# A change to a kernel

A Trainium2 kernel in Tile for eight cores. Each change is traced through the code before it is run; then its result is given, and at the end why.

## The inputs

From the reference program:

~~~python
kernel_name = 'mk_perceiver_d1_seqx_r2_e246e9'
~~~

The reference program's inputs, by name, type and shape, before any split over the cores:

~~~text
x: bfloat16 [8, 64, 512]
ctx_1024: bfloat16 [8, 1601, 512]
L0_xattn_Wq: bfloat16 [512, 512]
L0_xattn_bq: bfloat16 [512]
L0_xattn_Wk: bfloat16 [512, 512]
L0_xattn_bk: bfloat16 [512]
L0_xattn_Wv: bfloat16 [512, 512]
L0_xattn_bv: bfloat16 [512]
L0_xattn_Wo: bfloat16 [512, 512]
L0_xattn_bo: bfloat16 [512]
L0_attn_Wk: bfloat16 [512, 64]
L0_attn_Wv: bfloat16 [512, 64]
L0_attn_Wq: bfloat16 [8, 512, 64]
L0_attn_Wp: bfloat16 [512, 512]
L0_attn_bp: bfloat16 [512]
L0_ffn_rW: bfloat16 [512, 8]
L0_ffn_rb: bfloat16 [8]
L0_ffn_W1: bfloat16 [8, 512, 2048]
L0_ffn_b1: bfloat16 [8, 2048]
L0_ffn_W2: bfloat16 [8, 2048, 512]
L0_ffn_b2: bfloat16 [8, 512]
L0_ffn_sW1: bfloat16 [2, 512, 2048]
L0_ffn_sb1: bfloat16 [2, 2048]
L0_ffn_sW2: bfloat16 [2, 2048, 512]
L0_ffn_sb2: bfloat16 [2, 512]
~~~

## The kernel

This version passes the check below.

~~~python
import concourse.bass as bass
from concourse import mybir
from concourse.masks import make_identity
F32 = mybir.dt.float32
BF = mybir.dt.bfloat16
ACT = mybir.ActivationFunctionType
ALU = mybir.AluOpType
AX = mybir.AxisListType
CORES = ("core_a", "core_b", "hbm")
PAIR4 = ("core_b", "hbm")
E = 512
NKV = 1601
NT = 13
NEG = -1.0e30
EPS = 1e-5
def input_shard_spec():
    return {
        "x": (CORES, None, None),
        "ctx_1024": (CORES, None, None),
        "L0_ffn_W1": (CORES, None, None),
        "L0_ffn_b1": (CORES, None),
        "L0_ffn_W2": (CORES, None, None),
        "L0_ffn_b2": (CORES, None),
        "L0_ffn_sW1": ("core_a", None, PAIR4),
        "L0_ffn_sb1": ("core_a", PAIR4),
        "L0_ffn_sW2": ("core_a", PAIR4, None),
        "L0_ffn_sb2": ("core_a", None),
    }
def kv_rows(i):
    return 128 if i < 12 else 65
def kernel(tc, ins, outs):
    nc = tc.nc
    out = outs[0]
    g = ins
    pid = nc.vector.partition_id()
    nc.scalar.preload_act_table_set("natural_log_exp_and_others")
    with (
        tc.sbuf_pool(name="const", bufs=1) as cp,
        tc.sbuf_pool(name="wts", bufs=1) as wp,
    ):
        ident = cp.tile([128, 128], BF, name="ident")
        make_identity(nc, ident[:])
        ones = cp.tile([1, 128], BF, name="ones")
        nc.gpsimd.memset(ones[:], 1.0)
        eps = cp.tile([64, 1], F32, name="eps")
        nc.gpsimd.memset(eps[:], EPS)
        x_sb = cp.tile([64, E], BF, name="x_sb")
        ctx = wp.tile([128, NT, E], BF, name="ctx")
        body = g["ctx_1024"][0, 0:1536, :].rearrange("(p n) e -> p n e", n=12)
        def load_nat(name, eng):
            t = wp.tile([128, 4, E], BF, name="nat_" + name)
            eng.dma_start(out=t[:], in_=g[name][:, :].rearrange("(o p) e -> p o e", p=128))
            return t
        nc.scalar.dma_start(out=x_sb[:], in_=g["x"][0, :, :])
        wk = load_nat("L0_xattn_Wk", nc.sync)
        nc.scalar.dma_start(out=ctx[:, 0:2, :], in_=body[:, 0:2, :])
        nc.sync.dma_start(out=ctx[:, 2:4, :], in_=body[:, 2:4, :])
        wq = load_nat("L0_xattn_Wq", nc.scalar)
        wv = load_nat("L0_xattn_Wv", nc.sync)
        for a in range(4, 12, 4):
            nc.sync.dma_start(out=ctx[:, a : a + 4, :], in_=body[:, a : a + 4, :])
        nc.sync.dma_start(out=ctx[0:65, 12, :], in_=g["ctx_1024"][0, 1536:NKV, :])
        wo = load_nat("L0_xattn_Wo", nc.sync)
        def bcast(name, ap, n):
            t = cp.tile([n, E], BF, name=name)
            nc.gpsimd.dma_start(out=t[:], in_=ap.partition_broadcast(n))
            return t
        def row(name, ap):
            t = cp.tile([1, E], BF, name=name)
            nc.gpsimd.dma_start(out=t[:], in_=ap)
            return t
        def cols(name, ap, n):
            t = cp.tile([128, n], BF, name=name)
            nc.gpsimd.dma_start(out=t[:], in_=ap.rearrange("(o p) -> p o", p=128))
            f = cp.tile([128, n], F32, name=name + "f")
            nc.gpsimd.tensor_copy(f[:], t[:])
            return f
        bk = cols("bk", g["L0_xattn_bk"][:], 4)
        bq = cols("bq", g["L0_xattn_bq"][:], 4)
        bvr = row("bvr", g["L0_xattn_bv"][:][None, :])
        bvp = cp.tile([1, 2, 2, 4, 32], BF, name="bvp")
        for f in range(2):
            nc.gpsimd.tensor_copy(
                bvp[:, f], bvr[:].rearrange("p (f g e d) -> p f e g d", f=2, g=4, e=2)[:, f]
            )
        bo = row("bo", g["L0_xattn_bo"][:][None, :])
        bp = row("bp", g["L0_attn_bp"][:][None, :])
        b1 = cols("b1", g["L0_ffn_b1"][0, :], 16)
        sb1 = cols("sb1", g["L0_ffn_sb1"][0, :], 4)
        b2 = bcast("b2", g["L0_ffn_b2"][0, :], 128)
        sb2 = row("sb2", g["L0_ffn_sb2"][0, :][None, :])
        rb = cp.tile([128, 8], BF, name="rb")
        nc.gpsimd.dma_start(out=rb[:], in_=g["L0_ffn_rb"][:].partition_broadcast(128))
        awk = wp.tile([128, 4, 64], BF, name="awk")
        nc.sync.dma_start(out=awk[:], in_=g["L0_attn_Wk"][:, :].rearrange("(k p) d -> p k d", p=128))
        awv = wp.tile([128, 4, 64], BF, name="awv")
        nc.sync.dma_start(out=awv[:], in_=g["L0_attn_Wv"][:, :].rearrange("(k p) d -> p k d", p=128))
        awq = wp.tile([128, 4, 8, 64], BF, name="awq")
        for k in range(4):
            nc.sync.dma_start(
                out=awq[:, k, :, :],
                in_=g["L0_attn_Wq"][:, k * 128 : (k + 1) * 128, :].rearrange("h p d -> p h d"),
            )
        awp = wp.tile([128, 4, E], BF, name="awp")
        nc.sync.dma_start(out=awp[:], in_=g["L0_attn_Wp"][:, :].rearrange("(k p) d -> p k d", p=128))
        rw = wp.tile([128, 4, 8], BF, name="rw")
        nc.sync.dma_start(out=rw[:], in_=g["L0_ffn_rW"][:, :].rearrange("(k p) d -> p k d", p=128))
        sw1 = wp.tile([128, 4, E], BF, name="sw1")
        nc.sync.dma_start(out=sw1[:], in_=g["L0_ffn_sW1"][0, :, :].rearrange("(k p) d -> p k d", p=128))
        sw2 = wp.tile([128, 4, E], BF, name="sw2")
        nc.sync.dma_start(out=sw2[:], in_=g["L0_ffn_sW2"][0, :, :].rearrange("(k p) d -> p k d", p=128))
        w1 = wp.tile([128, 4, 2048], BF, name="w1")
        for k in range(4):
            nc.sync.dma_start(out=w1[:, k, :], in_=g["L0_ffn_W1"][0, k * 128 : (k + 1) * 128, :])
        w2 = wp.tile([128, 16, E], BF, name="w2")
        for k in range(0, 16, 4):
            nc.sync.dma_start(
                out=w2[:, k : k + 4, :],
                in_=g["L0_ffn_W2"][0, k * 128 : (k + 4) * 128, :].rearrange("(k p) d -> p k d", p=128),
            )
        def layernorm(pool, src, outp, tag):
            st = pool.tile([64, 6], F32, name="st_" + tag)
            mv = pool.tile([64, 2], F32, name="mv_" + tag)
            nc.vector.bn_stats(out=st[:], in_=src)
            nc.vector.bn_aggr(out=mv[:], in_=st[:])
            lv = pool.tile([64, 1], F32, name="lv_" + tag)
            nc.scalar.activation(lv[:], mv[:, 1:2], ACT.Ln, bias=eps[:])
            rs = pool.tile([64, 1], F32, name="rs_" + tag)
            nc.scalar.activation(rs[:], lv[:], ACT.Exp, scale=-0.5)
            nm = pool.tile([64, 1], F32, name="nm_" + tag)
            nc.vector.scalar_tensor_tensor(nm[:], mv[:, 0:1], -1.0, rs[:], op0=ALU.mult, op1=ALU.mult)
            nc.vector.tensor_scalar(
                outp[:, 0:256], src[:, 0:256], mv[:, 0:1], rs[:], op0=ALU.subtract, op1=ALU.mult
            )
            nc.scalar.activation(outp[:, 256:512], src[:, 256:512], ACT.Identity, bias=nm[:], scale=rs[:])
        mine = cp.tile([128, 4, 64], BF, name="mine")
        every = cp.tile([128, 8, 4, 64], BF, name="every")
        x2b = cp.tile([64, E], BF, name="x2b")
        x2r = cp.tile([16, 4, E], BF, name="x2r")
        with (
            tc.sbuf_pool(name="xa", bufs=1) as xp,
            tc.sbuf_pool(name="xs", bufs=3) as sp,
            tc.psum_pool(name="pmm", bufs=3) as pm,
        ):
            zero = xp.tile([128, 512], BF, name="zero")
            nc.vector.memset(zero[:], 0.0)
            pw0 = pm.tile([128, 512], F32, name="warm", tag="mm")
            for _ in range(7):
                nc.tensor.matmul(pw0[:], zero[:, 0:128], zero[:], start=True, stop=True)
            flip = [0]
            def evac(dst, src):
                flip[0] += 1
                if flip[0] % 2:
                    nc.vector.tensor_copy(dst, src)
                else:
                    nc.scalar.copy(dst, src)
            def transpose_w(nat, name, perm=False):
                t = xp.tile([128, 4, E], BF, name="T_" + name, tag="T_wq" if name == "wo" else "T_" + name)
                for c in range(4):
                    p = pm.tile([128, E], BF, name="mm_b", tag="mm")
                    for o in range(4):
                        if perm:
                            src = nat[:, o, c].rearrange("p g d -> p (g d)")
                        else:
                            src = nat[:, o, c * 128 : (c + 1) * 128]
                        nc.tensor.transpose(p[:, o * 128 : (o + 1) * 128], src, ident[:])
                    evac(t[:, c, :], p[:])
                return t
            ctxT = xp.tile([128, 4, NT * 128], BF, name="ctxT")
            kT = xp.tile([128, 4, NT * 128], BF, name="kT")
            v = xp.tile([128, NT, 8, 66], BF, name="v")
            nc.vector.memset(v[:, :, :, 64:66], 1.0)
            qbd = xp.tile([128, 4, 256], BF, name="qbd")
            nc.vector.memset(qbd[:], 0.0)
            def ctx_transpose(i):
                r = kv_rows(i)
                p = pm.tile([128, 4, 128], BF, name="mm_c", tag="mm")
                for c in range(4):
                    nc.tensor.transpose(
                        p[:, c, 0:r], ctx[0:r, i, c * 128 : (c + 1) * 128], ident[0:r, 0:r]
                    )
                nc.vector.tensor_copy(ctxT[:, :, i * 128 : i * 128 + r], p[:, :, 0:r])
            def k_part(c, o):
                lo = c * 512
                w = min(512, NKV - lo)
                p = pm.tile([128, 512], F32, name="mm_k", tag="mm")
                for k in range(4):
                    nc.tensor.matmul(
                        p[:, 0:w],
                        wkT[:, k, o * 128 : (o + 1) * 128],
                        ctxT[:, k, lo : lo + w],
                        start=k == 0,
                        stop=k == 3,
                    )
                nc.scalar.activation(kT[:, o, lo : lo + w], p[:, 0:w], ACT.Identity, bias=bk[:, o : o + 1])
            def v_tile(i):
                r = kv_rows(i)
                p = pm.tile([128, 512], F32, name="mm_v", tag="mm")
                for k in range(4):
                    nc.tensor.matmul(
                        p[0:r, :],
                        ctxT[:, k, i * 128 : i * 128 + r],
                        wvT[:, k, :],
                        start=k == 0,
                        stop=k == 3,
                    )
                src = p[0:r, :].rearrange("p (a d) -> p a d", d=64)
                if i % 2:
                    nc.scalar.copy(v[0:r, i, :, 0:64], src)
                else:
                    nc.vector.tensor_copy(v[0:r, i, :, 0:64], src)
            wkT = transpose_w(wk, "wk")
            for i in range(4):
                ctx_transpose(i)
            xln = xp.tile([64, E], BF, name="xln")
            layernorm(xp, x_sb[:], xln[:], "0")
            for o in range(4):
                k_part(0, o)
            wqT = transpose_w(wq, "wq")
            xT = xp.tile([128, 4, 64], BF, name="xT")
            p = pm.tile([128, 4, 64], BF, name="mm_x", tag="mm")
            for c in range(4):
                nc.tensor.transpose(p[:, c, :], xln[:, c * 128 : (c + 1) * 128], ident[0:64, 0:64])
            nc.vector.tensor_copy(xT[:], p[:])
            p = pm.tile([128, 4, 64], F32, name="mm_q", tag="mm")
            for o in range(4):
                for k in range(4):
                    nc.tensor.matmul(
                        p[:, o, :],
                        wqT[:, k, o * 128 : (o + 1) * 128],
                        xT[:, k, :],
                        start=k == 0,
                        stop=k == 3,
                    )
            qb = xp.tile([128, 4, 64], F32, name="qb")
            nc.vector.tensor_tensor(qb[:], p[:], bq[:, :, None].broadcast_to([128, 4, 64]), op=ALU.add)
            for j in range(4):
                nc.vector.tensor_scalar(
                    qbd[32 * j : 32 * j + 32, :, 64 * j : 64 * j + 64],
                    qb[32 * j : 32 * j + 32, :, :],
                    32.0**-0.5,
                    None,
                    op0=ALU.mult,
                )
            wvT = transpose_w(wv, "wv")
            av = pm.tile([128, 2, 512], F32, name="av", tag="av", bufs=1)
            def scores(i):
                r = kv_rows(i)
                s = sp.tile([128, 1024], BF, name="s")
                for hf in range(2):
                    pp = pm.tile([128, 512], F32, name="sc", tag="sc")
                    for gg in range(2):
                        gi = hf * 2 + gg
                        nc.tensor.matmul(
                            pp[0:r, gg * 256 : gg * 256 + 256],
                            kT[:, gi, i * 128 : i * 128 + r],
                            qbd[:, gi, :],
                            start=True,
                            stop=True,
                        )
                    t = sp.tile([128, 512], BF, name="t")
                    if (2 * i + hf) % 5 == 4:
                        nc.scalar.activation(t[0:r], pp[0:r], ACT.Relu, scale=-1.0)
                    else:
                        nc.vector.tensor_scalar(t[0:r], pp[0:r], -1.0, 0.0, op0=ALU.mult, op1=ALU.max)
                    ln = sp.tile([128, 512], F32, name="ln")
                    nc.scalar.activation(ln[0:r], t[0:r], ACT.Ln, bias=1.0)
                    rr = sp.tile([128, 512], BF, name="rr")
                    nc.scalar.activation(rr[0:r], ln[0:r], ACT.Exp, scale=-1.0)
                    nc.vector.scalar_tensor_tensor(
                        s[0:r, hf * 512 : hf * 512 + 512], pp[0:r], 1.0, rr[0:r], op0=ALU.add, op1=ALU.max
                    )
                return s
            def attend(i, s):
                r = kv_rows(i)
                for a in range(8):
                    nc.tensor.matmul(
                        av[:, a // 4, (a % 4) * 65 : (a % 4) * 65 + 65],
                        s[0:r, a * 128 : a * 128 + 128],
                        v[0:r, i, a, 0:65],
                        start=(i == 0 and a % 4 == 0),
                        stop=(i == NT - 1 and a % 4 == 3),
                        skip_group_check=True,
                    )
            wop = xp.tile([128, 4, 4, 4, 32], BF, name="wop")
            for c in range(4):
                nc.gpsimd.tensor_copy(
                    wop[:, :, c],
                    wo[:, :, (c // 2) * 256 : (c // 2) * 256 + 256].rearrange(
                        "p o (g b d) -> p o g b d", g=4, b=2
                    )[:, :, :, c % 2, :],
                )
            for i in range(4, 8):
                ctx_transpose(i)
            LA = 8
            for i in range(NT):
                s = scores(i)
                if i + LA < NT:
                    ctx_transpose(i + LA)
                if i < 12:
                    k_part(i // 4 + 1, i % 4)
                v_tile(i)
                attend(i, s)
                s_last = s
            mask = cp.tile([128, 4, 64], BF, name="mask")
            nc.gpsimd.memset(mask[:], 0.0)
            for h2 in range(2):
                nc.gpsimd.affine_select(
                    out=mask[64 * h2 : 64 * h2 + 64],
                    in_=mask[64 * h2 : 64 * h2 + 64],
                    compare_op=ALU.is_ge,
                    fill=NEG,
                    base=0,
                    pattern=[[0, 4], [-1, 64]],
                    channel_multiplier=1,
                )
            sb2h = cp.tile([1, E], BF, name="sb2h")
            nc.gpsimd.tensor_scalar(sb2h[:], sb2[:], 0.125, None, op0=ALU.mult)
            woT = transpose_w(wop, "wo", perm=True)
            xacc = pm.tile([64, E], F32, name="xacc", tag="mm")
            nc.tensor.matmul(xacc[:], ident[0:64, 0:64], x_sb[:], start=True, stop=False, skip_group_check=True)
            nc.tensor.matmul(xacc[:], ones[:, 0:64], bo[:], start=False, stop=False, skip_group_check=True)
            bvb = xp.tile([128, 4, 64], BF, name="bvb")
            p = pm.tile([128, 4, 64], F32, name="mm_bv", tag="mm")
            bvf = bvp[:].rearrange("p f e g d -> p (f e g d)")
            for c in range(4):
                nc.tensor.matmul(p[:, c, :], bvf[:, c * 128 : c * 128 + 128], ones[:, 0:64], start=True, stop=True)
            nc.vector.tensor_copy(bvb[:], p[:])
            for c in range(4):
                nc.tensor.matmul(
                    xacc[:], bvb[:, c, :], woT[:, c, :], start=False, stop=False, skip_group_check=True
                )
            junk = pm.tile([128, 512], F32, name="junk", tag="sc")
            def fill(w, m, n):
                for _ in range(n):
                    nc.tensor.matmul(
                        junk[0 : w.shape[1], 0 : m.shape[1]], w, m, start=True, stop=True, skip_group_check=True
                    )
            avv = av[:, :, 0:260].rearrange("p b (a d) -> p b a d", d=65)
            fill(s_last[0:65, 0:128], s_last[0:65, 0:512], 8)
            rden = xp.tile([128, 2, 4], F32, name="rden")
            nc.vector.reciprocal(rden[:], avv[:, :, :, 64])
            cn = xp.tile([128, 2, 4, 32], BF, name="cn")
            for h2 in range(2):
                sl = slice(64 * h2, 64 * h2 + 64)
                nc.vector.tensor_tensor(
                    cn[sl],
                    avv[sl, :, :, 32 * h2 : 32 * h2 + 32],
                    rden[sl, :, :, None].broadcast_to([64, 2, 4, 32]),
                    op=ALU.mult,
                )
            cT = xp.tile([128, 2, 128], BF, name="cT")
            p = pm.tile([128, 2, 128], BF, name="mm_ct", tag="mm")
            for hf in range(2):
                nc.tensor.transpose(p[:, hf, :], cn[:, hf, :, :].rearrange("p a d -> p (a d)"), ident[:])
            nc.vector.tensor_copy(cT[:], p[:])
            fill(cn[:, 0].rearrange("p a d -> p (a d)"), woT[:, 0, :], 2)
            for c in range(4):
                nc.tensor.matmul(
                    xacc[:],
                    cT[:, c // 2, (c % 2) * 64 : (c % 2) * 64 + 64],
                    woT[:, c, :],
                    start=False,
                    stop=False,
                    skip_group_check=True,
                )
            fill(cT[:, 1, :], woT[:, 0, :], 10)
            yln = xp.tile([64, E], BF, name="yln")
            layernorm(xp, xacc[:], yln[:], "1")
            yT = xp.tile([128, 4, 64], BF, name="yT")
            p = pm.tile([128, 4, 64], BF, name="p_yt", tag="sc")
            for c in range(4):
                nc.tensor.transpose(p[:, c, :], yln[:, c * 128 : (c + 1) * 128], ident[0:64, 0:64])
            nc.vector.tensor_copy(yT[:], p[:])
            fill(yln[:, 0:128], yln[:], 2)
            pq = [pm.tile([64, 4, 64], F32, name=f"pq{i}", tag="sc") for i in range(2)]
            pk = pm.tile([64, 2, 64], F32, name="pk", tag="mm")
            for k in range(4):
                nc.tensor.matmul(pk[:, 0, :], awk[:, k, :], yT[:, k, :], start=k == 0, stop=k == 3)
            for k in range(4):
                nc.tensor.matmul(pk[:, 1, :], yT[:, k, :], awv[:, k, :], start=k == 0, stop=k == 3)
            for h in range(8):
                for k in range(4):
                    nc.tensor.matmul(
                        pq[h // 4][:, h % 4, :], awq[:, k, h, :], yT[:, k, :], start=k == 0, stop=k == 3
                    )
            pS = pm.tile([128, 4, 64], F32, name="pS", tag="sc")
            nc.tensor.matmul(
                pS[:].rearrange("p a d -> p (a d)"),
                ident[:],
                mask[:].rearrange("p a d -> p (a d)"),
                start=True,
                stop=False,
                skip_group_check=True,
            )
            kv_sb = xp.tile([64, 2, 64], BF, name="kv_sb")
            nc.scalar.copy(kv_sb[:], pk[:])
            q_sb = xp.tile([64, 8, 64], BF, name="q_sb")
            nc.vector.tensor_copy(q_sb[:, 0:4, :], pq[0][:])
            nc.scalar.copy(q_sb[:, 4:8, :], pq[1][:])
            for a in range(4):
                nc.tensor.matmul(
                    pS[:, a, :],
                    q_sb[:, 2 * a : 2 * a + 2, :].rearrange("p a d -> p (a d)"),
                    kv_sb[:, 0, :],
                    start=False,
                    stop=True,
                    skip_group_check=True,
                )
            fill(q_sb[:, 6:8, :].rearrange("p a d -> p (a d)"), awp[0:64, 0, :], 12)
            mx = xp.tile([128, 4], F32, name="mx")
            nc.vector.tensor_reduce(mx[:], pS[:], axis=AX.X, op=ALU.max)
            nmx = xp.tile([128, 4], F32, name="nmx")
            nc.vector.tensor_scalar(nmx[:], mx[:], -(512.0**-0.5), None, op0=ALU.mult)
            ex = xp.tile([128, 4, 64], F32, name="ex")
            sme = xp.tile([128, 4], F32, name="sme")
            for a in range(4):
                nc.scalar.activation(
                    ex[:, a, :],
                    pS[:, a, :],
                    ACT.Exp,
                    bias=nmx[:, a : a + 1],
                    scale=512.0**-0.5,
                    accum_out=sme[:, a : a + 1],
                )
            rse = xp.tile([128, 4], F32, name="rse")
            nc.vector.reciprocal(rse[:], sme[:])
            pb = xp.tile([128, 4, 64], BF, name="pb")
            nc.vector.tensor_tensor(pb[:], ex[:], rse[:, :, None].broadcast_to([128, 4, 64]), op=ALU.mult)
            pT = pm.tile([64, 4, 128], BF, name="pT", tag="sc")
            for a in range(4):
                nc.tensor.transpose(pT[:, a, :], pb[:, a, :], ident[:])
            pT_sb = xp.tile([64, 4, 2, 64], BF, name="pT_sb")
            nc.vector.tensor_copy(pT_sb[:].rearrange("p a b d -> p (a b d)"), pT[:].rearrange("p a d -> p (a d)"))
            fill(pb[:, 2:4, :].rearrange("p a d -> p (a d)"), awp[:, 0, :], 2)
            po = pm.tile([128, 4, 64], F32, name="po", tag="mm")
            for h2 in range(2):
                nc.tensor.matmul(
                    po[64 * h2 : 64 * h2 + 64, :, :],
                    kv_sb[:, 1, :],
                    pT_sb[:, :, h2, :],
                    start=True,
                    stop=True,
                )
            nc.tensor.matmul(xacc[:], ones[:, 0:64], bp[:], start=False, stop=False, skip_group_check=True)
            o_sb = xp.tile([128, 4, 64], BF, name="o_sb")
            nc.vector.tensor_copy(o_sb[:], po[:])
            for a in range(4):
                nc.tensor.matmul(
                    xacc[:], o_sb[:, a, :], awp[:, a, :], start=False, stop=a == 3, skip_group_check=True
                )
            fill(o_sb[:, 2:4, :].rearrange("p a d -> p (a d)"), awp[:, 0, :], 11)
            zln = xp.tile([64, E], BF, name="zln")
            layernorm(xp, xacc[:], zln[:], "2")
            p = pm.tile([128, 4, 64], BF, name="p_zt", tag="mm")
            for c in range(4):
                nc.tensor.transpose(p[:, c, :], zln[:, c * 128 : (c + 1) * 128], ident[0:64, 0:64])
            nc.vector.tensor_copy(mine[:], p[:])
            fill(zln[:, 384:512], zln[:], 14)
            nc.scalar.copy(x2b[:], xacc[:])
            for j in range(4):
                nc.sync.dma_start(out=x2r[:, j, :], in_=x2b[16 * j : 16 * j + 16, :])
        with tc.collective(replica_groups=[list(range(8))], shared_outs=[every[:]], sems=1) as cc:
            (recv,) = cc.sems
            n = cc.remote_dma_broadcast_einops(every[:], mine[:], remote_sem=recv, repeat="R p k t -> S p R k t")
            cc.wait_inc(recv, n, acquire=[every[:]])
        with (
            tc.sbuf_pool(name="fo", bufs=1) as fp,
            tc.sbuf_pool(name="fa", bufs=1) as xp,
            tc.sbuf_pool(name="fs", bufs=2) as sp,
            tc.psum_pool(name="pf", bufs=3) as pm,
        ):
            part = [fp.tile([128, E], BF, name=f"part{j}") for j in range(4)]
            red = [fp.tile([16, E], BF, name=f"red{j}") for j in range(4)]
            fin = [fp.tile([16, E], BF, name=f"fin{j}") for j in range(4)]
            allf = [fp.tile([16, 8, E], BF, name=f"allf{j}") for j in range(4)]
            sw2h = xp.tile([128, 4, E], BF, name="sw2h")
            nc.gpsimd.tensor_scalar(sw2h[:], sw2[:], 0.5, None, op0=ALU.mult)
            hs = xp.tile([128, 4, 4, 8, 16], BF, name="hs")
            for o in range(4):
                p = pm.tile([128, 512], F32, name="p_h", tag="h")
                for k in range(4):
                    nc.tensor.matmul(
                        p[:].rearrange("p (r t) -> p r t", t=64),
                        sw1[:, k, o * 128 : (o + 1) * 128],
                        every[:, :, k, :],
                        start=k == 0,
                        stop=k == 3,
                    )
                nc.scalar.activation(
                    hs[:, o].rearrange("p j r a -> p r j a"),
                    p[:].rearrange("p (r j a) -> p r j a", j=4, a=16),
                    ACT.Gelu,
                    bias=sb1[:, o : o + 1],
                )
            wts = xp.tile([128, 4], F32, name="wts")
            xc = xp.tile([128, 4, 4, 128], BF, name="xc")
            for j in range(4):
                nc.vector.tensor_copy(
                    xc[:, j].rearrange("p k (r t) -> p r k t", t=16), every[:, :, :, 16 * j : 16 * j + 16]
                )
            pgt = pm.tile([128, 4, 8], F32, name="pgt", tag="g", bufs=1)
            for j in range(4):
                for k in range(4):
                    nc.tensor.matmul(pgt[:, j, :], xc[:, j, k, :], rw[:, k, :], start=k == 0, stop=k == 3)
            gt = xp.tile([128, 4, 8], F32, name="gt")
            nc.vector.tensor_tensor(gt[:], pgt[:], rb[:, None, :].broadcast_to([128, 4, 8]), op=ALU.add)
            m8 = xp.tile([128, 4, 8], F32, name="m8")
            for j in range(4):
                nc.vector.max(m8[:, j, :], gt[:, j, :])
            ge = xp.tile([128, 4], F32, name="ge")
            nc.vector.tensor_copy(ge[:, :, None], gt[:, :, bass.ds(pid, 1)])
            sel = xp.tile([128, 4], F32, name="sel")
            nc.vector.tensor_tensor(sel[:], ge[:], m8[:, :, 1], op=ALU.is_ge)
            msum = xp.tile([128, 4], F32, name="msum")
            nc.vector.tensor_tensor(msum[:], m8[:, :, 0], m8[:, :, 1], op=ALU.add)
            dlt = xp.tile([128, 4], F32, name="dlt")
            nc.vector.scalar_tensor_tensor(dlt[:], ge[:], 2.0, msum[:], op0=ALU.mult, op1=ALU.subtract)
            th = xp.tile([128, 4], F32, name="th")
            nc.scalar.activation(th[:], dlt[:], ACT.Tanh, scale=0.5)
            nc.vector.tensor_scalar(th[:], th[:], 0.5, 0.5, op0=ALU.mult, op1=ALU.add)
            nc.vector.tensor_tensor(wts[:], th[:], sel[:], op=ALU.mult)
            h = xp.tile([128, 16, 4, 8, 16], BF, name="h")
            ysh = xp.tile([128, 4, E], F32, name="ysh")
            def hidden(o):
                p = pm.tile([128, 512], F32, name="p_h2", tag="h")
                for k in range(4):
                    nc.tensor.matmul(
                        p[:].rearrange("p (r t) -> p r t", t=64),
                        w1[:, k, o * 128 : (o + 1) * 128],
                        every[:, :, k, :],
                        start=k == 0,
                        stop=k == 3,
                    )
                nc.scalar.activation(
                    h[:, o].rearrange("p j r a -> p r j a"),
                    p[:].rearrange("p (r j a) -> p r j a", j=4, a=16),
                    ACT.Gelu,
                    bias=b1[:, o : o + 1],
                )
            def shared_out(j):
                p1 = pm.tile([128, 512], F32, name="p_s", tag="s", bufs=1)
                nc.tensor.matmul(p1[:], ones[:], sb2h[:], start=True, stop=False)
                for o in range(4):
                    nc.tensor.matmul(
                        p1[:], hs[:, o, j].rearrange("p r a -> p (r a)"), sw2h[:, o, :], start=False, stop=o == 3
                    )
                nc.vector.scalar_tensor_tensor(
                    ysh[:, j, :], b2[:], wts[:, j : j + 1], p1[:], op0=ALU.mult, op1=ALU.add
                )
            for o in range(16):
                hidden(o)
                if o % 4 == 3:
                    shared_out(o // 4)
            for j in range(4):
                p2 = pm.tile([128, 512], F32, name="p_y", tag="y", bufs=2)
                for o in range(16):
                    nc.tensor.matmul(
                        p2[:], h[:, o, j].rearrange("p r a -> p (r a)"), w2[:, o, :], start=o == 0, stop=o == 15
                    )
                nc.vector.scalar_tensor_tensor(
                    part[j][:], p2[:], wts[:, j : j + 1], ysh[:, j, :], op0=ALU.mult, op1=ALU.add
                )
                with tc.collective(
                    replica_groups=[list(range(8))],
                    shared_outs=[red[j][:], allf[j][:]],
                    shared_ins=[part[j][:], fin[j][:]],
                    sems=2,
                ) as cc:
                    r1, r2 = cc.sems
                    n = cc.remote_dma_broadcast_einops(
                        red[j][:], part[j][:], remote_sem=r1, reduce="R (S a) f -> S a f", op=ALU.add
                    )
                    cc.wait_inc(r1, n, acquire=[red[j][:]], acquire_for_writing=[part[j][:]])
                    nc.vector.tensor_tensor(fin[j][:], red[j][:], x2r[:, j, :], op=ALU.add)
                    n = cc.remote_dma_broadcast_einops(
                        allf[j][:], fin[j][:], remote_sem=r2, repeat="R a f -> S a R f"
                    )
                    cc.wait_inc(r2, n, acquire=[allf[j][:]])
                nc.sync.dma_start(
                    out=out[:, 16 * j : 16 * j + 16, :].rearrange("r a f -> a r f"),
                    in_=allf[j][:],
                )
~~~

## The check

Each version is built for the chip and then run in the instruction-level simulator with its race detector on. The run must end, and the outputs must be finite and agree with the reference within bounds. A version can fail by a data race, a semaphore race, a deadlock, NaN or inf, wrong values, a read of memory that it has not written, or a refusal by the build. The simulator fills memory that was never written with NaN and refuses most reads of bytes that still belong to an earlier tile. Tile gives a tile its slot at its first write; tiles of one tag take their slots in the order in which the code first writes them, while other ready work may be reordered; a deadlock over slots is found when the kernel is built. The race detector takes semaphore waits and drains, with what follows from them, as order. Queue order serves between TensorE's matmuls and transposes, except in the row-tile case below; on another engine it does not order a compute instruction's write after an earlier compute instruction's read, whatever the distance. It also counts as data races, when nothing orders them, two engines on one PSUM bank and 32-partition quadrant, reads included; two matmuls from different row tiles of one tiling mode into one bank and quadrant; and two Pool instructions in which different Q7 cores both read or both write the same 16 partitions, the cores being counted from each operand's start partition. A wait on an engine's compute instruction covers its earlier compute instructions. Most reads of SBUF or PSUM bytes last written under another tensor's name are refused, padding included.

## Change 1, to the kernel above

~~~diff
--- before.py
+++ after.py
@@ -142,11 +142,15 @@
             tc.sbuf_pool(name="xs", bufs=3) as sp,
             tc.psum_pool(name="pmm", bufs=3) as pm,
         ):
+            def fill(w, m, n):
+                junk = pm.tile([128, 512], F32, name="junk", tag="sc")
+                for _ in range(n):
+                    nc.tensor.matmul(
+                        junk[0 : w.shape[1], 0 : m.shape[1]], w, m, start=True, stop=True, skip_group_check=True
+                    )
             zero = xp.tile([128, 512], BF, name="zero")
             nc.vector.memset(zero[:], 0.0)
-            pw0 = pm.tile([128, 512], F32, name="warm", tag="mm")
-            for _ in range(7):
-                nc.tensor.matmul(pw0[:], zero[:, 0:128], zero[:], start=True, stop=True)
+            fill(zero[:, 0:128], zero[:], 7)
             flip = [0]
             def evac(dst, src):
                 flip[0] += 1
@@ -205,17 +209,14 @@
                         stop=k == 3,
                     )
                 src = p[0:r, :].rearrange("p (a d) -> p a d", d=64)
-                if i % 2:
-                    nc.scalar.copy(v[0:r, i, :, 0:64], src)
-                else:
-                    nc.vector.tensor_copy(v[0:r, i, :, 0:64], src)
+                nc.vector.tensor_copy(v[0:r, i, :, 0:64], src)
             wkT = transpose_w(wk, "wk")
+            fill(wk[:, 3, 0:128], wk[:, 3, :], 4)
             for i in range(4):
                 ctx_transpose(i)
+            fill(ctx[:, 3, 0:128], ctx[:, 3, :], 4)
             xln = xp.tile([64, E], BF, name="xln")
             layernorm(xp, x_sb[:], xln[:], "0")
-            for o in range(4):
-                k_part(0, o)
             wqT = transpose_w(wq, "wq")
             xT = xp.tile([128, 4, 64], BF, name="xT")
             p = pm.tile([128, 4, 64], BF, name="mm_x", tag="mm")
@@ -242,7 +243,8 @@
                     None,
                     op0=ALU.mult,
                 )
-            wvT = transpose_w(wv, "wv")
+            for o in range(4):
+                k_part(0, o)
             av = pm.tile([128, 2, 512], F32, name="av", tag="av", bufs=1)
             def scores(i):
                 r = kv_rows(i)
@@ -290,11 +292,13 @@
                         "p o (g b d) -> p o g b d", g=4, b=2
                     )[:, :, :, c % 2, :],
                 )
-            for i in range(4, 8):
-                ctx_transpose(i)
             LA = 8
             for i in range(NT):
                 s = scores(i)
+                if i == 0:
+                    wvT = transpose_w(wv, "wv")
+                    for n in range(4, 8):
+                        ctx_transpose(n)
                 if i + LA < NT:
                     ctx_transpose(i + LA)
                 if i < 12:
@@ -330,12 +334,6 @@
                 nc.tensor.matmul(
                     xacc[:], bvb[:, c, :], woT[:, c, :], start=False, stop=False, skip_group_check=True
                 )
-            junk = pm.tile([128, 512], F32, name="junk", tag="sc")
-            def fill(w, m, n):
-                for _ in range(n):
-                    nc.tensor.matmul(
-                        junk[0 : w.shape[1], 0 : m.shape[1]], w, m, start=True, stop=True, skip_group_check=True
-                    )
             avv = av[:, :, 0:260].rearrange("p b (a d) -> p b a d", d=65)
             fill(s_last[0:65, 0:128], s_last[0:65, 0:512], 8)
             rden = xp.tile([128, 2, 4], F32, name="rden")
~~~

### Trace

1. Hunks in order.
   - Hunk 1 defines `fill` at the top of the block. Each call now makes its own `junk` tile, [128,512] F32, tag "sc". The warm-up moves from an "mm" tile to `fill(zero[:, 0:128], zero[:], 7)`.
   - Hunk 2 evacuates every `v_tile` on VectorE, adds `fill` on `wk[:, 3, ...]` and on `ctx[:, 3, ...]`, and removes the early `k_part(0, o)` calls.
   - Hunk 3 removes the early `wvT = transpose_w(wv, "wv")` and puts `k_part(0, o)` there.
   - Hunk 4 moves the `wvT` transposes and `ctx_transpose(4..7)` into trip i == 0, after `scores(0)`.
   - Hunk 5 removes the single long-lived `junk` and the old `fill`.

2. PSUM space. Tag "mm" has 3 slots of one bank and "sc" has 3 slots of one bank. `av` is [128,2,512] F32, 4096 bytes, so 2 banks. That makes 3 + 3 + 2 = 8 banks, exactly the eight in the Trainium skill's page on PSUM. `junk` is 512 × 4 = 2048 bytes, one bank, and joins an existing tag, so nothing grows.

3. Names. Is `junk` or `fill` used before it exists? `fill` is defined after `pm` opens and before its first call, and no other printed line names `junk`. `wvT` is a variable of `kernel` read by the closure `v_tile`. The first call, `v_tile(0)`, comes after the `if i == 0:` body in the same trip, so the cell is bound. The loop `for n in range(4, 8)` sets `n` in the kernel scope; `fill` has its own parameter `n`, and the later `n = cc.remote_dma_broadcast_einops(...)` assigns before use. The `i` of the outer loop is not overwritten, because the inner loop uses `n`.

4. Operands of the new fills.
   - `zero` is memset on all 128 partitions, 512 columns, before the fill.
   - `wk[:, 3, 0:128]` has shape [128,128] and `wk[:, 3, :]` is [128,512]. The integer index drops a dimension, as `woT[:, 0, :]` does in an existing fill. Both are BF, in SBUF, and were written by the DMA in `load_nat`, which covers o = 0..3.
   - `ctx[:, 3, :]` is written on all partitions by `ctx[:, 2:4, :]`. The partially written chunk is 12, which these fills do not touch.
   - The output is `junk[0:128, 0:512]`, one bank, 512 columns, the legal limit. Every operand starts at partition 0, so there is no second row tile at another position.

5. Are the moved reads of `ctxT` still preceded by their writers? `k_part(0, o)` reads columns 0..511, written by `ctx_transpose(0..3)` further up. In trip 0, `scores(0)` reads `kT[:, gi, 0:128]`, written by `k_part(0, 0..3)` just before the `av` line. Then transposes 4..7 write columns 512..1023, `ctx_transpose(8)` follows, and only then does `k_part(1, 0)` read columns 512..1023. The order inside the trip is the right one.

6. A middle trip and the last. In trip 4, `scores(4)` reads columns 512..639 of all four `o`, written by `k_part(1, 0..3)` in trips 0..3. Then `ctx_transpose(12)` writes 1536..1600, and `k_part(2, 0)` reads 1024..1535, from transposes 8..11 in trips 0..3. In trip 8, `k_part(3, 0)` reads w = 1601 − 1536 = 65 columns, written in trip 4. In trip 12, `scores(12)` reads 65 columns of `kT` finished in trip 11, and `v_tile(12)` reads 65 columns of `ctxT`. Nothing reads unwritten bytes.

7. `v_tile` on VectorE only. One tensor input from PSUM, output BF in SBUF: legal. The ones columns 64:66 come from a VectorE memset and the copy writes 0:64, disjoint. `attend` reads `v[0:r, i, a, 0:65]`, and Tile tracks the writer on its new engine. The removed ScalarE copies were not waits that other code relied on by hand.

8. Can "sc" deadlock? First writes go in code order: three early junks, 26 `sc` tiles, then junk(8), junk(2), junk(10), `p_yt`, junk(2), `pq0`, `pq1`, `pS`, junk(12), `pT`, junk(2), junk(11), junk(14). The early junks have only matmuls as accessors, so their release needs PE progress alone. Each `sc` tile is released by the `t` instruction and the `scalar_tensor_tensor`, whose inputs come from that same tile.

9. The tight point: `pq0`, `pq1` and `pS` hold all three slots when junk(12) wants one. `pq0` is freed by `nc.vector.tensor_copy(q_sb[:, 0:4, :], pq[0][:])` and `pq1` by the scalar copy. Neither depends on the fill. The fill's own operand `q_sb[:, 6:8, :]` waits for the `pq1` copy anyway. `pT` then takes the other freed slot while `pS` may still be read by the `Exp` activations. Earlier, `pq0`, `pq1` and `pS` need `p_yt` gone (the `yT` copy frees it) and junk(2) gone (PE only). No cycle closes.

10. Can "mm" deadlock? Its order is wk ×4, ctx ×4, wq ×4, `mm_x`, `mm_q`, k ×4, wv ×4, ctx 4..7, ctx 8, k, v, and so on. Each is evacuated by one copy depending on nothing later: `mm_q` by the `qb` add, `mm_k` by the `bk` activation. `xacc` still holds one slot through the tail, leaving two, and the warm-up's slot is no longer taken.

11. Written bits and bank conflicts. `start=True` in a fill clears the bits of its whole bank. Is a live group in that bank? A live tile owns its bank, and `pS` (mask with start, then adds with `start=False`) and `xacc` stay live across the fills, so junk gets other banks. `av` has its own two banks, so the fill of 8 beside `reciprocal` does not share a bank with VectorE. When a slot that VectorE or ScalarE was reading passes to junk, the tile release depends on all accessors, so PE waits.

12. Stale data. After a junk tile, a successor such as `p_yt` or `pp` is read only where it was written: `pp[0:r]` over 512 columns from the two score matmuls of 256 columns each, and `p_yt` in full by four transposes. `pq` halves are written in full by four heads each. For r = 65 the reads stop at 65, so no byte under the name "junk" is read.

13. SBUF tags are unchanged. "T_wq" still passes from `wqT` to `woT`: `wqT` was last read by `mm_q`, well before. The collectives, their semaphores and the tail are untouched. The arithmetic is unchanged apart from a copy on another engine.

14. Weighing. No fault was found. The riskiest new access is junk(12) claiming an "sc" slot while `pq0`, `pq1` and `pS` are live; the two `q_sb` copies close it. The next is `k_part(1, 0)` after the moved transposes, closed by their place ahead of it in trip 0. The forecast is a pass, with a small remainder for slot behaviour of the scheduler.

Verdict before the run: it passes the check (chance of passing: 92 in 100).

### Result

The version passed the check.

## Why change 1 passed

A near version read memory that it had not written, or went out of bounds:

~~~text
concourse.bass_interp.WorkerFailure: Worker process crashed during simulation: 1 (exit code 1), 2 (exit code 1), 3 (exit code 1), 4 (exit code 1), 5 (exit code 1), 6 (exit code 1), 7 (exit code 1), 8 (exit code 1)
Worker 1 raised RuntimeError: Attempt to read data for sbuf tensor ctxT_209 (id: 44) accessed memory that's partially uninitialized
(The other workers' errors are in this exception's `raised`, and on stderr.)
~~~

From that version to this one:

~~~diff
--- before.py
+++ after.py
@@ -298,6 +298,6 @@
                 if i == 0:
                     wvT = transpose_w(wv, "wv")
-                if i < 4:
-                    ctx_transpose(i + 4)
+                    for n in range(4, 8):
+                        ctx_transpose(n)
                 if i + LA < NT:
                     ctx_transpose(i + LA)
~~~

The place where it could most easily have broken is `k_part(i // 4 + 1, i % 4)` in the trip with i == 0. That call is `k_part(1, 0)`. With `lo = c * 512` and w = 512 it reads `ctxT[:, k, 512:1024]`, the columns that `ctx_transpose(4)` to `ctx_transpose(7)` write, 128 each. The change moves those four transposes into the loop, and `for n in range(4, 8): ctx_transpose(n)` keeps all four ahead of the read in code order.

The near version shows what that line prevents. Its `if i < 4: ctx_transpose(i + 4)` writes only columns 512 to 639 in trip 0, besides 1024 to 1151 from `ctx_transpose(i + LA)`. `k_part(1, 0)` then reads 384 columns, 640 to 1023, that nothing has written. The message names `ctxT_209` as "partially uninitialized", which fits. It names no instruction, so `k_part(1, 0)` is the likely first reader; `k_part(1, 1)` and `k_part(1, 2)` would lack 256 and 128 columns.

The deciding rule comes from the check and the message: a matmul's read of bytes not yet written is refused. Tile orders a read and a write of the same bytes as the code writes them, so a transpose written after the reader cannot supply it. Later reads are served: `k_part(2, 0)` in trip 4 needs transposes 8 to 11, written in trips 0 to 3.

On a chip. No chip run of this version is shown, and a pass in the simulator leaves that open.

The trace in hindsight. The forecast was right. Step 5 decided it: transposes 4 to 7 fill columns 512 to 1023 before `k_part(1, 0)` reads them, and that is exactly what the near version broke. Step 6 carried the count correctly through trips 4, 8 and 12. Step 9 errs in one remark: `pT` is first written by transposes of `pb`, which needs all four `Exp` results, so `pS` is no longer being read by then; its finding of no deadlock stands. Step 14 placed `k_part(1, 0)` second, behind the slot claim by `junk` before `pT`; the near version's run shows the `ctxT` order to be a place where a small edit does fail. The result settles the open doubt about the scheduler's slots: the "sc" and "mm" tags found no deadlock in the build. No step rested on left-out lines.

To carry over. When producers are moved into a loop beside their consumer, compare the columns the consumer reads in its first trip with the columns written by then: here `k_part(1, 0)` in trip 0 needs the four tiles of `ctx_transpose(4)` to `ctx_transpose(7)`, so one of these per trip is too late.
